# A change to a kernel

A Trainium2 kernel in raw Bass. Each change is traced through the code before it is run; then its result is given, and at the end why.

## The inputs

The reference program's inputs, by name, type and shape:

~~~text
x: float32 [1, 512, 512]
ctx_1024: float32 [1, 8192, 512]
itok_BxS_0_4095: int32 [1, 512]
itok_BxS2_1_4095: int32 [1, 8192]
L0_xattn_W_q: float32 [512, 512]
L0_xattn_b_q: float32 [512]
L0_xattn_W_kv: float32 [512, 1024]
L0_xattn_b_kv: float32 [1024]
L0_xattn_W_o: float32 [512, 512]
L0_xattn_b_o: float32 [512]
L0_attn_w_qkv: float32 [512, 1536]
L0_attn_w_o: float32 [512, 512]
L0_attn_log_scale: float32 [16]
L0_ffn_router_w: float32 [32, 512]
L0_ffn_router_bias: float32 [32]
L0_ffn_gate_w: float32 [32, 128, 512]
L0_ffn_up_w: float32 [32, 128, 512]
L0_ffn_down_w: float32 [32, 512, 128]
L0_ffn_sgate_w: float32 [512, 512]
L0_ffn_sup_w: float32 [512, 512]
L0_ffn_sdown_w: float32 [512, 512]
~~~

## The kernel

This version passes the check below. Parts that the changes do not touch are left out, as marked.

~~~python
# ... lines 1 to 3 stand in the diff
import concourse.bass as bass
from concourse import mybir
F32 = mybir.dt.float32
F32R = mybir.dt.float32r
I32 = mybir.dt.int32
ALU = mybir.AluOpType
ACT = mybir.ActivationFunctionType
AX = mybir.AxisListType.X
T = 512
D = 512
NKEY = 8192
NCH = 16
NE = 36
SCALE = 1.0 / math.sqrt(32.0)
EPS = 1e-5
MAGIC = 12582912.0
INV2PI = 0.15915494309189535
P2A = 6.28125
P2B = 0.0019353071795864769
HALF_PI = 1.5707963267948966
NEG = -1.0e30
class Engine:
    def __init__(self, e, sem):
        self.e, self.sem, self.n, self.seen = e, sem, 0, {}
    def wait(self, *marks):
        for m in marks:
            if m is None:
                continue
            if isinstance(m, list):
                self.wait(*m)
                continue
            sem, value = m
            if self.seen.get(id(sem), 0) < value:
                self.e.wait_ge(sem, value)
                self.seen[id(sem)] = value
    def sig(self, ins):
        self.n += 1
        ins.then_inc(self.sem, 1)
        return (self.sem, self.n)
    def last(self):
        return (self.sem, self.n) if self.n else None
# ... lines 45 to 52 left out
def build(nc, A, out):
    top = ExitStack()
    with top:
        def sem(name):
            return top.enter_context(nc.semaphore(name))
        PE = Engine(nc.tensor, sem("pe_done"))
        DV = Engine(nc.vector, sem("dve_done"))
        AC = Engine(nc.scalar, sem("act_done"))
        PL = Engine(nc.gpsimd, sem("pool_done"))
        SP = Engine(nc.sync, sem("sp_done"))
        lanes = []
        def lane(name):
            lanes.append(Lane(sem(name)))
# ... lines 66 to 71 left out
        def barrier(but=()):
            marks = [x.last() for x in (PE, DV, AC, PL)] + [(l.sem, l.n) for l in lanes if l.n and l not in but]
            for x in (PE, DV, AC, PL, SP):
                x.wait(marks)
        def split(src, hi, lo, ready, free=None, lo_engine=None):
            AC.wait(ready, free)
            m = AC.sig(nc.scalar.copy(hi, src))
            x = lo_engine or DV
            x.wait(ready, free, m)
            return x.sig(x.e.tensor_tensor(lo, src, hi.bitcast(F32), ALU.subtract))
        def mm3(o, lh, ll, rh, rl, nk, first=True, last=True, between=None):
            for k in range(nk):
                for i, (a_, b_) in enumerate(((lh, rh), (lh, rl), (ll, rh))):
                    ins = nc.tensor.matmul(o, a_(k), b_(k), start=first and k + i == 0,
                                           stop=last and k == nk - 1 and i == 2)
# ... lines 87 to 94 left out
        PS = top.enter_context(nc.psum_tensor("PS", [128, 8, 512], F32))
        base, sbp = stack()
        ident = sbp("ident", [128, 128])
        cst = sbp("cst", [128, 48])
        ones = sbp("ones", [128, 32])
        X = sbp("X", [128, 4, 512])
        st6 = sbp("st6", [128, 4, 6])
        mv = sbp("mv", [128, 4, 2])
        rstd = sbp("rstd", [128, 4])
        epst = sbp("epst", [128, 1])
        hpi = sbp("hpi", [128, 1])
# ... lines 106 to 111 left out
        t_const = l_c.dma(SP, ident[:, :], A["c_ident"])
        t_const = l_c.dma(SP, cst[:, :], A["cst"])
        t_ones = DV.sig(nc.vector.memset(ones[:, :], 1.0))
        DV.sig(nc.vector.memset(hpi[:, :], HALF_PI))
        t_eps = DV.sig(nc.vector.memset(epst[:, :], EPS))
        def warm(n, bank):
            for i in range(n):
                nc.tensor.matmul(PS[:, bank, 0:128], ident[:, :], ident[:, :], start=True, stop=True)
        def normalize(src, xn, t, ready):
            DV.wait(ready)
            m = DV.sig(nc.vector.bn_stats(st6[:, t, :], src[:, t, :]))
            DV.wait(m)
            m = DV.sig(nc.vector.bn_aggr(mv[:, t, :], st6[:, t, :]))
            AC.wait(m, t_eps)
            m = AC.sig(nc.scalar.activation(rstd[:, t:t + 1], mv[:, t, 1:2], ACT.Sqrt, bias=epst[:, 0:1]))
            DV.wait(m)
            m = DV.sig(nc.vector.reciprocal(rstd[:, t:t + 1], rstd[:, t:t + 1]))
            DV.wait(m)
            return DV.sig(nc.vector.tensor_scalar(xn[:, t, :], src[:, t, :], mv[:, t, 0:1], rstd[:, t:t + 1],
                                                  ALU.subtract, ALU.mult))
        def transpose_tile(xn, hT, lT, t, ready):
            PE.wait(ready, t_const)
            for c in range(4):
                ins = nc.tensor.transpose(PS[:, 4 + t, c * 128:(c + 1) * 128], xn[:, t, c * 128:(c + 1) * 128], ident[:, :])
            cols = slice(t * 128, (t + 1) * 128)
            return split(PS[:, 4 + t, :].rearrange("p (c n) -> p c n", c=4), hT[:, :, cols], lT[:, :, cols], PE.sig(ins))
        def transpose_split(blk, hT, lT, ready, free=None):
            PE.wait(ready, t_const, free)
            tr = []
            for c in range(4):
                for t in range(4):
                    ins = nc.tensor.transpose(PS[:, c, t * 128:(t + 1) * 128], blk(t, c), ident[:, :])
                tr.append(PE.sig(ins))
            done = []
            for c in range(4):
                done.append(split(PS[:, c, :], hT[:, c, :], lT[:, c, :], tr[c], free))
            return done
        cross, sbc = stack()
        nm = sbc("nm", [128, 16, 4])
        R = [sbc(f"R{i}", [128, 4, 512], F32R) for i in range(4)]
        cs2 = sbc("cs2", [128, 2, 4, 512])
        W0 = [sbc(f"W0{i}", [128, 4, 512]) for i in range(2)]
        o3 = sbc("o3", [128, 512])
# ... lines 155 to 159 left out
        kh = [x_[:, :, 0:512] for x_ in khd]
# ... lines 161 to 169 left out
        def write_parts(q, ln, parts, first=0):
            for i, p_ in enumerate(parts):
                m_ = ln.dma(q, qscr[first + i], p_[:, :, :])
            return m_
        def Qs(p_, ix, cols=slice(0, 512)):
            x_ = (Wh, Wl)[ix // 8]
            o_ = ix % 8 * 512
            return x_[p_, o_ // 1024, o_ % 1024 + cols.start:o_ % 1024 + cols.stop]
        s1b, sbx = stack()
        y = [sbx(f"y{i}", [128, 4, 512]) for i in range(1)]
        yh, yl = R[0:2], R[2:4]
        kr = [sbx(f"kr{i}", [128, 4, 512]) for i in range(2)]
        ks, vo = W0[0], [W0[1]]
        cs = [sbx(f"cs{i}", [128, 2, 512]) for i in range(2)]
        ang, nn = [cs2[:, i, :, :].rearrange("p a b -> p (a b)")[:, 0:1536] for i in range(2)]
        cosv = sbx("cosv", [128, 1536])
        sinv = sbx("sinv", [128, 1536])
        wq, wk, wv, xn, qsw = ks, vo[0], kr[1], qe, cs2[:, 0, :, :]
# ... lines 188 to 226 left out
        for part in (P2A, P2B):
# ... lines 228 to 248 left out
        def cosines():
            AC.wait(opening["abs"], t_eps)
# ... lines 251 to 258 left out
        def layer_norm():
            AC.wait(t_st, t_eps)
# ... lines 261 to 271 left out
        def query_input():
            PE.wait(opening["xn"])
            for t in range(4):
                for c in range(4):
                    ins = nc.tensor.transpose(PS[:, t, c * 128:(c + 1) * 128], xn[:, t, c * 128:(c + 1) * 128], ident[:, :])
                cols = slice(t * 128, (t + 1) * 128)
# ... lines 278 to 291 left out
        def rotate_query(g):
            z, x_ = qsw[:, g, :], qe[:, g, :]
# ... lines 294 to 316 left out
        halves = [(i + 16) % 32 for i in range(32)]
        maxfree, cycle, half = [None] * 3, [0], {}
        bank = [0, [None, None]]
# ... lines 320 to 326 left out
        def load_y(c):
            if c < NCH:
                SP.wait(yhm.get(c - 1), ylm.get(c - 1))
                yin[c] = load_input(c)
        def load_cs(c):
            if c < NCH:
                SP.wait(ropes.get((c - 2, 3)))
# ... lines 334 to 336 left out
        def y_high(c, k):
            AC.wait(yin[c], k_use.get(c - 2))
            yhm[c] = AC.sig(nc.scalar.copy(yh[c % 2][:, k, :], y[0][:, k, :]))
        def y_low(c):
            E = PL if c > 1 else DV
            E.wait(yin[c], k_use.get(c - 2), yhm[c])
# ... lines 343 to 345 left out
        def rope(c, g):
            x, z, ct = kr[c % 2][:, g, :], ks[:, g, :], cs[c % 2]
            DV.wait(kev[c][g], opening["wq"], ropes.get((c - 1, g)))
# ... lines 349 to 355 left out
            E.wait(ropes[c, g], max_last.get(c - 2))
# ... lines 357 to 359 left out
        def key_high(c, g):
            x_ = khd[c % 2]
            AC.wait(ropes[c, g], max_last.get(c - 2), kh_out.get(c - 2))
            khm[c, g] = AC.sig(nc.scalar.copy(x_[:, g, 0:512], kr[c % 2][:, g, :]))
        def key_low(c):
            PL.wait(PL.last(), khm[c, 3], kl_out.get(c - 1), k_use[-1])
# ... lines 366 to 371 left out
        def score_pairs(c, g, qp, which, left, right):
            for t in range(2):
                qt = 2 * qp + t
                for hd in range(4):
                    rows = slice(32 * hd, 32 * hd + 32)
# ... lines 377 to 385 left out
        def larger(c, g, qp, hp, i, b, *marks):
            DV.wait(*marks)
            for j in range(2):
                for t in range(2):
                    m = DV.sig(nc.vector.tensor_tensor_reduce(
                        out=rel[i][:, j, t, :], in0=PS[:, 2 * b + j, t * 256:(t + 1) * 256], in1=rel[i][:, j, t, :],
                        scale=1.0, scalar=NEG, op0=ALU.add, op1=ALU.max,
                        accum_out=mpart[:, 4 * (2 * hp + j) + g, 2 * qp + t, c:c + 1]))
# ... lines 394 to 428 left out
        def maxima_out(g):
            DV.wait(DV.last())
            t_nmg[g] = DV.sig(nc.vector.tensor_reduce(nm[:, g:16:4, :], mpart[:, g:16:4, :, :], AX, ALU.max, negate=True))
        def maxima_rows(g):
            b = 7 if g else 6
            PE.wait(t_nmg[g], bank[1][0], nm_free.get(g - 1))
# ... lines 435 to 445 left out
        def load_k(n):
            g, c, i = n // NCH, n % NCH, n % 3
            if n < NB:
                SP.wait(qk_use.get(n - 3))
# ... lines 450 to 452 left out
        def load_v(n):
            g, c, i = n // NCH, n % NCH, n % 3
            if n < NB:
                SP.wait(pv_use.get(n - 3))
                vin[n] = l_v[i].dma(SP, vt[i], vscr[g, c].rearrange("p (j n) -> p j n", j=4))
        def first_keys():
# ... lines 459 to 463 left out
            PL.wait(PL.last(), max_last[NCH - 2], kh_out[NCH - 2])
            t_k1.append(PL.sig(nc.gpsimd.memset(kp[0][96:97, :, :].bitcast(F32), 1.0)))
        def second_keys():
# ... lines 467 to 470 left out
            PL.wait(PL.last(), kl_out[NCH - 1])
# ... lines 472 to 516 left out
        for c, u in order:
            kev.setdefault(c, [])
            if True:
# ... lines 520 to 542 left out
                if u < 4:
                    AC.wait(kl_m.get(c - 2))
                    m = AC.sig(nc.scalar.activation(kr[c % 2][:, u, :], PS[:, 6 + b, :], ACT.Identity,
                                                    bias=cst[:, 12 + u:13 + u]))
                    kev[c].append(m)
                else:
                    AC.wait(v_out.get(c - 1))
# ... lines 550 to 563 left out
        PL.wait(PL.last(), max_last[NCH - 1], kh_out[NCH - 1])
        t_k1.append(PL.sig(nc.gpsimd.memset(kp[2][96:97, :, :].bitcast(F32), 1.0)))
# ... lines 566 to 570 left out
        acc = [W0, [sb2(f"acc1{i}", [128, 4, 512]) for i in range(2)]]
# ... lines 572 to 575 left out
        on = [sb2("on0", [128, 512]), o3]
        bo = sb2("bo", [128, 512])
        load_k(2)
        t_pos = l_a.dma(SP, n2[:, :], A["c_pos"].to_broadcast([128, 512]))
        t_wo = l_w.dma(SP, acc[1][0][:, :, :], A["wo_x"].rearrange("(k p) n -> p k n", p=128))
        def angle_steps():
            ts, tt = nc.gpsimd.tensor_scalar, nc.gpsimd.tensor_tensor
            yield lambda: ts(pr2[:, :], n2[:, :], cst[:, 2:3], None, ALU.mult)
            for g in range(4):
                a = cs2[:, 1, g, :]
                yield lambda: ts(a, pr2[:, :], ex[:, g:g + 1], None, ALU.mult)
                yield lambda: ts(n2[:, :], a, INV2PI, MAGIC, ALU.mult, ALU.add)
                yield lambda: ts(n2[:, :], n2[:, :], MAGIC, None, ALU.subtract)
                for part in (P2A, P2B):
                    yield lambda: ts(tm2[:, :], n2[:, :], part, None, ALU.mult)
                    yield lambda: tt(a, a, tm2[:, :], ALU.subtract)
                yield lambda: ts(a, a, 3.1415925, -3.1415925, ALU.min, ALU.max)
        PL.wait(t_pos, t_ex)
        steps = angle_steps()
        def angle_step(after):
            for step in itertools.islice(steps, 1):
                PL.wait(PL.last(), after)
                PL.sig(step())
# ... lines 599 to 609 left out
        def denominators(g):
            PE.wait(accm[64 * g + 62], accm[64 * g + 61])
            for i in range(2):
                for hd in range(4):
                    ins = nc.tensor.matmul(PS[32 * hd:32 * hd + 32, 7, :], ones[:, :], acc[g % 2][i][:, hd, :],
                                           start=False, stop=i == 1)
            accfree[g % 2] = final[g] = PE.sig(ins)
        def outputs(g):
            DV.wait(final[g])
            m_ = DV.sig(nc.vector.reciprocal(rec[:, :], DEN))
# ... lines 620 to 622 left out
            m_ = DV.sig(nc.vector.tensor_tensor(o[:, :], o[:, :], rec[:, :], ALU.mult))
            t_ots[g] = m_
            return free
        def output_parts(g):
            o = on[g % 2]
            AC.wait(t_ots[g])
            h_ = AC.sig(nc.scalar.activation(R[0][:, g, :], o[:, :], ACT.Identity, bias=cst[:, 16 + g:17 + g]))
            DV.wait(h_)
            t_ots[g] = DV.sig(nc.vector.scalar_tensor_tensor(R[1][:, g, :], o[:, :], cst[:, 16 + g:17 + g],
                                                             R[0][:, g, :].bitcast(F32), ALU.add, ALU.subtract))
        t_ots = {}
        onm = {}
        def scores(p):
            s, pr = p // 2, p % 2
            n, j = s // 4, s % 4
            g = s // 64
            b = p % 3
            PE.wait(kin[n], t_k1[n % 3], spfree[b], t_qst[g], t_qmx[g])
            for i in range(2):
                hd = 2 * pr + i
                ins = nc.tensor.matmul(PS[:, 2 * b + i, :], kp[n % 3][0:97, hd, j * 128:(j + 1) * 128],
                                       Qs(slice(0, 97), 4 * hd + g), start=True, stop=True)
            m = PE.sig(ins)
            if j == 3:
                qk_use[n] = m
            AC.wait(m, Pfree.get(s - 4), accm.get(s - 4))
            expm[s, pr] = spfree[b] = AC.sig(nc.scalar.activation(
                P[s % 4][:, 2 * pr:2 * pr + 2, :], PS[:, 2 * b:2 * b + 2, :], ACT.Exp, scale=SCALE))
        def add_up(s):
# ... lines 652 to 658 left out
            if nth < 2:
                DV.wait(accfree[g % 2], t_wos if g == 1 else None)
                accm[s] = DV.sig(nc.vector.tensor_copy(a[:, :, :], P[s % 4][:, :, :]))
            else:
                DV.wait(accm[before])
                accm[s] = DV.sig(nc.vector.tensor_tensor(a[:, :, :], a[:, :, :], P[s % 4][:, :, :], ALU.add))
        def values(z):
            n, j = z // 4, z % 4
            g, kt = z // 64, z % 64
            PE.wait(vin[n], expm[z, 0], expm[z, 1])
            if kt == 0:
                PE.wait(onm.get(g - 1))
            for hd in range(4):
                ins = nc.tensor.matmul(PS[32 * hd:32 * hd + 32, 6, :], vt[n % 3][:, j, 32 * hd:32 * hd + 32],
                                       P[z % 4][:, hd, :], start=kt == 0, stop=kt == 63)
            if kt == 63:
                m = PE.sig(ins)
                AC.wait(m)
                AC.wait(t_ots.get(g - 2))
                onm[g] = AC.sig(nc.scalar.copy(on[g % 2][:, :], O))
            if on_pe(kt):
                if kt == 7:
                    PE.wait(dfree)
                for hd in range(4):
                    ins = nc.tensor.matmul(PS[32 * hd:32 * hd + 32, 7, :], ones[:, :], P[z % 4][:, hd, :],
                                           start=kt == 7, stop=False)
            Pfree[z] = pv_use[n] = PE.sig(ins)
            if j == 3:
                load_k(n + 3)
                load_v(n + 3)
                if n < 3:
                    load_queries(n + 1)
                    load_rows(n + 1)
        queue, turn = [], 0
        t_bo = l_c.dma(SP, bo[:, :], A["b_o"].to_broadcast([128, 512]))
        l_qw = lane("l_qw")
        qw = {}
        def after_step(s_):
            if 128 <= s_ < 144 and s_ % 4 == 1:
                PL.wait(t_bo, expm[s_, 1])
                PL.sig(nc.gpsimd.tensor_tensor(X[:, s_ % 16 // 4, :], X[:, s_ % 16 // 4, :], bo[:, :], ALU.add))
            if s_ == 200:
                SP.wait(accfree[0])
                for i in range(2):
                    qw["in"] = l_qw.dma(SP, W0[i][:, :, :],
                                        A["w_qkv"].rearrange("(k p) n -> p k n", p=128)[:, :, i * 512:(i + 1) * 512])
            if s_ == 232:
                AC.wait(PL.last())
                t_abs.append(AC.sig(nc.scalar.activation(cs2[:, 0, :, :], cs2[:, 1, :, :], ACT.Abs)))
        t_abs = []
        for p in range(2 * total):
            scores(p)
            if p % 2:
                add_up(p // 2)
                queue.append(p // 2)
                if p // 2 % 5 == 4 and p // 2 > 20:
                    angle_step(expm[p // 2, 1])
                if p // 2 in (2, 3, 4):
                    maxima_rows(p // 2 - 1)
                after_step(p // 2)
                if p // 2 == 8:
                    t_wos = split(acc[1][0][:, :, :], R[2][:, :, :], R[3][:, :, :], t_wo, None, PL)
            if p % 3 < 2:
                continue
            turn += 1
            for _ in range(1 + (turn % 2 == 0)):
                if len(queue) > 2:
                    z = queue.pop(0)
                    values(z)
                    if z >= 64 and z % 64 == 1:
                        denominators(z // 64 - 1)
                    if z >= 64 and z % 64 == 2:
                        dfree = outputs(z // 64 - 1)
                    if z >= 64 and z % 64 == 6:
# ... lines 733 to 743 stand in the diff
        s2.close()
        two.close()
        me, sbe = stack()
        W = [sbe(f"We{i}", [128, 1536]) for i in range(3)]
        l_e = [lane(f"l_e{i}") for i in range(3)]
        rw = sbe("rw", [128, 4, 32])
        rwh = sbe("rwh", [128, 4, 32], F32R)
        rwl = sbe("rwl", [128, 4, 32], F32R)
        rb = sbe("rb", [128, 32])
        sq, sbq = stack()
# ... lines 754 to 769 stand in the diff
        t_vw = lane("l_vw").dma(SP, at_[:, :, :], wqkv[:, :, 1024:1536])
        l_m = lane("l_m")
        t_mask = l_m.dma(SP, mask[:, :], A["c_mask"])
        l_r = lane("l_router")
        l_r.dma(SP, rw[:, :, :], A["router_w"].rearrange("(k p) n -> p k n", p=128))
        t_rw = l_r.dma(SP, rb[:, :], A["router_b"].to_broadcast([128, 32]))
        wh, wl = ws[0] + [R[2]], ws[1] + [R[3]]
        def out_products(qt, o, ks_, first, last):
            for k in ks_:
                for i, (a_, b_) in enumerate(((0, 2), (0, 3), (1, 2))):
# ... lines 780 to 814 stand in the diff
        t_o3 = DV.sig(nc.vector.scalar_tensor_tensor(R[1][:, 3, :], o3[:, :], cst[:, 19:20], R[0][:, 3, :].bitcast(F32),
                                                     ALU.add, ALU.subtract))
        for qt in range(4):
            out_products(qt, PS[:, qt, :], (0, 1, 2), True, False)
        PE.wait(a, t_o3)
        t_out1 = [PE.sig(out_products(qt, PS[:, qt, :], (3,), False, True)) for qt in range(4)]
        def low_parts(part, src, hi_mark):
            for k in range(4):
                PL.wait(hi_mark)
                m_ = PL.sig(nc.gpsimd.tensor_tensor(wl[part][:, k, :], src[:, k, :], wh[part][:, k, :].bitcast(F32),
                                                    ALU.subtract))
            return m_
# ... lines 827 to 833 stand in the diff
        t_vws = low_parts(2, at_, m_vw)
        t_wsplit = [t_qws, t_kws, t_vws]
        SP.wait(t_qws)
        t_wo = lane("l_o").dma(SP, W0[0][:, :, :], A["w_o"].rearrange("(k p) n -> p k n", p=128))
        for e in range(3):
# ... lines 839 to 1021 stand in the diff
        xh3, xl3 = R[0], R[1]
        lgT = sbm("lgT", [32, 512])
        lg = sbm("lg", [128, 4, 32])
        sc = sbm("sc", [128, 4, 32])
        m8 = sbm("m8", [128, 4, 8])
        col = sbm("col", [128, 4, 4])
        rp = sbm("rp", [128, 4, 32])
        wT = sbm("wT", [NE, 512])
        Eh = [sbm(f"Eh{i}", [128, 1536], F32R) for i in range(4)]
        El = [sbm(f"El{i}", [128, 1536], F32R) for i in range(4)]
        wb = [sbm(f"wb{i}", [128, 512]) for i in range(3)]
        sg = [sbm(f"sg{i}", [128, 512]) for i in range(2)]
        hf_ = [sbm(f"hf{i}", [128, 512]) for i in range(2)]
        hh = [sbm(f"hh{i}", [128, 512], F32R) for i in range(2)]
        hl_ = [sbm(f"hl{i}", [128, 512], F32R) for i in range(2)]
        l_wb = [lane(f"l_wb{i}") for i in range(3)]
        win, wbin, es, dn, hm, sgm, um = {}, {}, {}, {}, {}, {}, {}
        def load_e(e):
            if e >= NE:
                return
            SP.wait(es.get(e - 3))
            win[e] = l_e[e % 3].dma(SP, W[e % 3][:, :], A["w_e"][e])
        def load_wb(e):
            if e >= NE:
                return
            SP.wait(hm.get(e - 3))
            wbin[e] = l_wb[e % 3].dma(SP, wb[e % 3][:, :], wscr[e:e + 1, :].to_broadcast([128, 512]))
        def split_e(e):
            if e < NE:
                es[e] = split(W[e % 3][:, :], Eh[e % 4][:, :], El[e % 4][:, :], win[e], dn.get(e - 4), PL)
        for e in range(3):
            win[e] = (l_e[e].sem, l_e[e].n)
        t_wT0 = PL.sig(nc.gpsimd.memset(wT[:, :], 1.0))
        PE.wait(t_rws, t_xT)
        m = PE.sig(mm3(PS[0:32, 0, :], lambda k: rwh[:, k, :], lambda k: rwl[:, k, :],
# ... lines 1057 to 1059 left out
        m = AC.sig(nc.scalar.copy(lgT[:, :], PS[0:32, 0, :]))
        split_e(1)
        PE.wait(m)
        for t in range(4):
            ins = nc.tensor.transpose(PS[:, 1, t * 32:(t + 1) * 32], lgT[:, t * 128:(t + 1) * 128], ident[0:32, 0:32])
        m = PE.sig(ins)
        DV.wait(m)
        for t in range(4):
            m = DV.sig(nc.vector.tensor_tensor(lg[:, t, :], PS[:, 1, t * 32:(t + 1) * 32], rb[:, :], ALU.add))
        DV.wait(m)
        m = DV.sig(nc.vector.tensor_reduce(col[:, :, 0], lg[:, :, :], AX, ALU.max, negate=True))
        AC.wait(m)
        for t in range(4):
            m = AC.sig(nc.scalar.activation(sc[:, t, :], lg[:, t, :], ACT.Exp, bias=col[:, t, 0:1],
                                            accum_out=col[:, t, 1:2]))
        DV.wait(m)
        m = DV.sig(nc.vector.reciprocal(col[:, :, 2], col[:, :, 1]))
        DV.wait(m)
        for t in range(4):
            m = DV.sig(nc.vector.tensor_scalar(sc[:, t, :], sc[:, t, :], col[:, t, 2:3], None, ALU.mult))
# ... lines 1080 to 1083 left out
        m = DV.sig(nc.vector.tensor_reduce(col[:, :, 3], m8[:, :, 0:4], AX, ALU.add))
# ... lines 1085 to 1087 left out
        m = DV.sig(nc.vector.reciprocal(col[:, :, 1], col[:, :, 3]))
# ... lines 1089 to 1095 left out
        m = DV.sig(nc.vector.tensor_tensor(rp[:, :, :], rp[:, :, :], sc[:, :, :], ALU.mult))
        DV.wait(m)
        for t in range(4):
            m = DV.sig(nc.vector.tensor_scalar(rp[:, t, :], rp[:, t, :], col[:, t, 1:2], None, ALU.mult))
        t_rp = m
        def weights_out():
            PE.wait(t_rp)
            for t in range(4):
                ins = nc.tensor.transpose(PS[0:32, 0, t * 128:(t + 1) * 128], rp[:, t, :], ident[:, :])
            m = PE.sig(ins)
            AC.wait(m, t_wT0)
            m = AC.sig(nc.scalar.copy(wT[0:32, :], PS[0:32, 0, :]))
# ... lines 1108 to 1110 left out
        PE.wait(t_xT)
        def weigh(e):
            x = hf_[e % 2][:, :]
            DV.wait(um[e], wbin[e])
            m_ = DV.sig(nc.vector.tensor_tensor(x, x, wb[e % 3][:, :], ALU.mult))
            hm[e] = split(x, hh[e % 2][:, :], hl_[e % 2][:, :], m_, dn.get(e - 2))
        for e in range(NE + 2):
            if e < NE:
# ... lines 1119 to 1123 left out
                for i in range(2):
                    PE.wait(um.get(e - 2))
# ... lines 1126 to 1129 left out
                    marks.append(PE.sig(ins))
# ... lines 1131 to 1135 left out
                AC.wait(marks[0], hm.get(e - 2))
                sgm[e] = AC.sig(nc.scalar.activation(sg[e % 2][:, :], G, ACT.Silu))
                DV.wait(sgm[e], marks[1], hm.get(e - 2))
                um[e] = DV.sig(nc.vector.tensor_tensor(hf_[e % 2][:, :], sg[e % 2][:, :], U, ALU.mult))
# ... lines 1140 to 1143 left out
            if e >= 2:
# ... lines 1145 to 1147 left out
                for t in range(4):
                    ins = mm3(PS[:, t, :], lambda k: hh[z % 2][:, t * 128:(t + 1) * 128],
                              lambda k: hl_[z % 2][:, t * 128:(t + 1) * 128], lambda k: H, lambda k: L, 1,
                              first=z == 0, last=z == NE - 1)
                dn[z] = PE.sig(ins)
        DV.wait(dn[NE - 1])
        for t in range(4):
            m = DV.sig(nc.vector.tensor_tensor(X[:, t, :], X[:, t, :], PS[:, t, :], ALU.add))
        SP.wait(m)
        l_out = lane("l_out")
        t_out = l_out.dma(SP, out.rearrange("o (t p) d -> p (o t) d", p=128), X[:, :, :])
        SP.wait([(l.sem, l.n) for l in lanes if l.n])
# ... lines 1160 to 1164 left out
def kernel(**inputs):
    import numpy as np
    import concourse.bacc as _bacc
    from concourse import mybir as _mybir
    from concourse.bass_utils import run_bass_kernel_spmd as _run
    I = {k: np.asarray(v) for k, v in inputs.items()}
# ... lines 1171 to 1183 left out
    cols = np.concatenate([perm, 512 + perm, 1024 + np.arange(512)])
    ar["w_qkv"] = np.ascontiguousarray(I["L0_attn_w_qkv"][:, cols])
# ... lines 1186 to 1192 left out
    cst = np.zeros((128, 48), f)
    cst[:, 0] = invf[p % 16]
    cst[:, 2] = inv2[p % 16]
    cst[:, 3] = invf[p % 16]
    cst[:, 20] = np.where(p % 32 < 16, -1.0, 1.0)
    for g in range(4):
        cst[:, 4 + g] = I["L0_attn_log_scale"][4 * g + p // 32]
        cst[:, 8 + g] = I["L0_xattn_b_q"][perm_x[128 * g + p]]
        cst[:, 12 + g] = I["L0_xattn_b_kv"][perm_x[128 * g + p]]
# ... lines 1202 to 1224 left out
    for name, a in ar.items():
        a = np.ascontiguousarray(a)
        feed["in_" + name] = a
        A[name] = nc.dram_tensor("in_" + name, a.shape, _mybir.dt.from_np(a.dtype), kind="ExternalInput").ap()
# ... lines 1229 to 1232 left out
~~~

## The check

Each version is built for the chip and then run in the instruction-level simulator with its race detector on. The run must end, and the outputs must be finite and agree with the reference within bounds. A version can fail by a data race, a semaphore race, a deadlock, NaN or inf, wrong values, a read of memory that it has not written, or a refusal by the build. The simulator fills memory that was never written with NaN and refuses most reads of bytes that still belong to an earlier tile.

## Change 1, to the kernel above

~~~diff
--- before.py
+++ after.py
@@ -1,3 +1,5 @@
+import collections
+import functools
 import itertools
 import math
 from contextlib import ExitStack
@@ -733,11 +735,6 @@
                         output_parts(z // 64 - 1)
         for z in queue:
             values(z)
-        AC.wait(PL.last(), t_eps)
-        m = t_abs[0]
-        t_sin = AC.sig(nc.scalar.activation(cs2[:, 1, :, :], cs2[:, 1, :, :], ACT.Sin, scale=cst[:, 20:21]))
-        AC.wait(m)
-        t_cs2 = AC.sig(nc.scalar.activation(cs2[:, 0, :, :], cs2[:, 0, :, :], ACT.Sin, scale=-1.0, bias=hpi[:, 0:1]))
         denominators(3)
         PE.wait(expm[total - 1, 0], expm[total - 1, 1])
         barrier()
@@ -754,16 +751,16 @@
         V2 = sbq("V2", [128, 4, 512])
         xn2 = V2
         qk = [sbq(f"qk{i}", [128, 4, 512]) for i in range(2)]
-        QKh = [sbq(f"QKh{i}", [128, 4, 512], F32R) for i in range(2)]
         swp = [sbq(f"swp{i}", [128, 512]) for i in range(2)]
         idr = sbq("idr", [128, 128], F32R)
-        onr = sbq("onr", [128, 128], F32R)
         mask = sbq("mask", [128, 256])
-        mkr = sbq("mkr", [128, 256], F32R)
-        mxz = [sbq(f"mxz{i}", [128, 4, 128]) for i in range(2)]
-        nmz = [sbq(f"nmz{i}", [128, 512], F32R) for i in range(2)]
-        Pt = [sbq(f"Pt{i}", [128, 4, 512]) for i in range(2)]
-        dn_ = [sbq(f"dn{i}", [128, 512]) for i in range(2)]
+        mkr = sbq("mkr", [128, 128], F32R)
+        nmx = sbq("nmx", [128, 64])
+        den = sbq("den", [128, 64])
+        recx = sbq("recx", [128, 512])
+        rt = [sbq(f"rt{i}", [128, 512]) for i in range(2)]
+        P2 = [sbq(f"P2{i}", [128, 4, 512]) for i in range(2)]
+        PT = [sbq(f"PT{j}", [128, 4, 512 - 128 * j]) for j in range(4)]
         at_ = sbq("at", [128, 4, 512])
         ws = [[sbq(f"w{p_}{x_}", [128, 4, 512], F32R) for p_ in "qk"] for x_ in "hl"]
         wqkv = A["w_qkv"].rearrange("(k p) n -> p k n", p=128)
@@ -780,35 +777,34 @@
                     ins = nc.tensor.matmul(o, R[a_][:, k, qt * 128:(qt + 1) * 128], R[b_][:, k, :],
                                            start=first and k == ks_[0] and i == 0, stop=last and k == ks_[-1] and i == 2)
             return ins
-        def norm_tiles(o, ready, xn, hT, lT, fill):
-            done = []
-            for p_ in range(2):
-                for qt in (2 * p_, 2 * p_ + 1):
-                    DV.wait(ready[qt])
-                    m_ = DV.sig(nc.vector.tensor_tensor(X[:, qt, :], X[:, qt, :], o[qt], ALU.add))
-                    DV.wait(m_)
-                    m_ = DV.sig(nc.vector.bn_stats(st6[:, qt, :], X[:, qt, :]))
-                    DV.wait(m_)
-                    m_ = DV.sig(nc.vector.bn_aggr(mv[:, qt, :], st6[:, qt, :]))
-                r_ = rstd[:, 2 * p_:2 * p_ + 2]
-                AC.wait(m_, t_eps)
-                m_ = AC.sig(nc.scalar.activation(r_, mv[:, 2 * p_:2 * p_ + 2, 1], ACT.Sqrt, bias=epst[:, 0:1]))
+        def norm_tiles(o, ready, xn, hT, lT, spare):
+            for qt in range(4):
+                DV.wait(ready[qt])
+                m_ = DV.sig(nc.vector.tensor_tensor(X[:, qt, :], X[:, qt, :], o[qt], ALU.add))
                 DV.wait(m_)
-                m_ = DV.sig(nc.vector.reciprocal(r_, r_))
+                m_ = DV.sig(nc.vector.bn_stats(st6[:, qt, :], X[:, qt, :]))
                 DV.wait(m_)
-                for qt in (2 * p_, 2 * p_ + 1):
-                    m_ = DV.sig(nc.vector.tensor_scalar(xn[:, qt, :], X[:, qt, :], mv[:, qt, 0:1], rstd[:, qt:qt + 1],
-                                                        ALU.subtract, ALU.mult))
-                    fill(qt)
-                    done.append(transpose_tile(xn, hT, lT, qt, m_))
-            return done
+                m_ = DV.sig(nc.vector.bn_aggr(mv[:, qt, :], st6[:, qt, :]))
+            AC.wait(m_, t_eps)
+            m_ = AC.sig(nc.scalar.activation(rstd[:, :], mv[:, :, 1], ACT.Sqrt, bias=epst[:, 0:1]))
+            DV.wait(m_)
+            m_ = DV.sig(nc.vector.reciprocal(rstd[:, :], rstd[:, :]))
+            DV.wait(m_)
+            scaled = [DV.sig(nc.vector.tensor_scalar(xn[:, qt, :], X[:, qt, :], mv[:, qt, 0:1], rstd[:, qt:qt + 1],
+                                                     ALU.subtract, ALU.mult)) for qt in range(4)]
+            for _ in range(18):
+                nc.tensor.matmul(PS[:, spare, :], hT[:, 0, 0:128], hT[:, 0, :], start=True, stop=True)
+            return [transpose_tile(xn, hT, lT, qt, scaled[qt]) for qt in range(4)]
+        AC.wait(t_abs, PL.last(), t_eps)
+        t_sin = AC.sig(nc.scalar.activation(cs2[:, 1, :, :], cs2[:, 1, :, :], ACT.Sin, scale=cst[:, 20:21]))
+        t_cs2 = AC.sig(nc.scalar.activation(cs2[:, 0, :, :], cs2[:, 0, :, :], ACT.Sin, scale=-1.0, bias=hpi[:, 0:1]))
         m = DV.sig(nc.vector.reciprocal(rec3[:, :], DEN))
         DV.wait(m)
         m = DV.sig(nc.vector.tensor_tensor(o3[:, :], o3[:, :], rec3[:, :], ALU.mult))
+        AC.wait(m)
+        a = AC.sig(nc.scalar.activation(R[0][:, 3, :], o3[:, :], ACT.Identity, bias=cst[:, 19:20]))
         AC.wait(qw["in"])
         m_qw = AC.sig(nc.scalar.copy(wh[0][:, :, :], W0[0][:, :, :]))
-        AC.wait(m)
-        a = AC.sig(nc.scalar.activation(R[0][:, 3, :], o3[:, :], ACT.Identity, bias=cst[:, 19:20]))
         m_kw = AC.sig(nc.scalar.copy(wh[1][:, :, :], W0[1][:, :, :]))
         AC.sig(nc.scalar.activation(dmy[:, 0:1], epst[:, 0:1], ACT.Sqrt))
         DV.wait(a)
@@ -827,7 +823,7 @@
         DV.wait(m_qw)
         t_qws = DV.sig(nc.vector.tensor_tensor(wl[0][:, :, :], W0[0][:, :, :], wh[0][:, :, :].bitcast(F32), ALU.subtract))
         t_kws = low_parts(1, W0[1], m_kw)
-        t_xT = norm_tiles([PS[:, qt, :] for qt in range(4)], t_out1, xn2, R[0], R[1], lambda t: warm(5, 4 + t))
+        t_xT = norm_tiles([PS[:, qt, :] for qt in range(4)], t_out1, xn2, R[0], R[1], 4)
         AC.wait(t_vw, t_out1)
         m_vw = AC.sig(nc.scalar.copy(wh[2][:, :, :], at_[:, :, :]))
         PL.wait(t_out1)
@@ -839,183 +835,161 @@
             l_e[e].dma(SP, W[e][:, :], A["w_e"][e])
         AC.wait(t_const)
         AC.sig(nc.scalar.copy(idr[:, :], ident[:, :]))
-        AC.sig(nc.scalar.activation(onr[:, :], ident[:, :], ACT.Identity, scale=0.0, bias=1.0))
         AC.wait(t_mask)
-        t_mkr = AC.sig(nc.scalar.copy(mkr[:, :], mask[:, :]))
-        for i in range(2):
-            t_mxz = PL.sig(nc.gpsimd.memset(mxz[i][:, :, :], 0.0))
+        t_mkr = AC.sig(nc.scalar.copy(mkr[:, :], mask[:, 0:128]))
         rows = [slice(32 * hd, 32 * hd + 32) for hd in range(4)]
-        evq, rot, hi, evv, kdone = {}, {}, {}, {}, {}
-        pbank, nproj = [t_out1[0], t_out1[1]], [0]
+        evq, rot, kdone = {}, {}, {}
+        free2, turn2 = [t_out1[0], t_out1[1]], [0]
+        def next_bank():
+            turn2[0] += 1
+            PE.wait(free2[turn2[0] % 2])
+            return turn2[0] % 2
+        def projection(part, u):
+            PE.wait(t_wsplit[part], t_xT)
+            b = next_bank()
+            cols = slice(u * 128, (u + 1) * 128)
+            for n in range(12):
+                k, i = n // 3, n % 3
+                if part < 2:
+                    l_, r_ = ((wh, 0), (wh, 1), (wl, 0))[i]
+                    ins = nc.tensor.matmul(PS[:, b, :], l_[part][:, k, cols], R[r_][:, k, :], start=n == 0, stop=n == 11)
+                else:
+                    l_, r_ = ((0, wh), (0, wl), (1, wh))[i]
+                    ins = nc.tensor.matmul(PS[:, b, :], R[l_][:, k, cols], r_[2][:, k, :], start=n == 0, stop=n == 11)
+            kdone[part, u] = m_ = PE.sig(ins)
+            AC.wait(m_)
+            if part == 0:
+                ins = nc.scalar.mul(qk[0][:, u, :], PS[:, b, :], SCALE)
+            else:
+                ins = nc.scalar.copy((qk[1] if part == 1 else V2)[:, u, :], PS[:, b, :])
+            free2[b] = evq[part, u] = AC.sig(ins)
         def rotate(part, g):
             x, z = qk[part][:, g, :], swp[part][:, :]
             DV.wait(evq[part, g], rot.get((part, g - 1)), t_sin, t_cs2)
-            a_ = DV.sig(nc.vector.stream_shuffle(z, x, halves))
-            DV.wait(a_)
+            m_ = DV.sig(nc.vector.stream_shuffle(z, x, halves))
+            DV.wait(m_)
             a_ = DV.sig(nc.vector.tensor_tensor(x, x, cs2[:, 0, g, :], ALU.mult))
             b_ = DV.sig(nc.vector.tensor_tensor(z, z, cs2[:, 1, g, :], ALU.mult))
             DV.wait(a_, b_)
             rot[part, g] = DV.sig(nc.vector.tensor_tensor(x, x, z, ALU.add))
-        def high(part, g):
-            AC.wait(rot[part, g])
-            hi[part, g] = AC.sig(nc.scalar.copy(QKh[part][:, g, :], qk[part][:, g, :]))
-        def projection(part, u):
-            b = nproj[0] % 2
-            nproj[0] += 1
-            o = PS[:, b, :]
-            for n in range(12):
-                k, i = n // 3, n % 3
-                if n == 0:
-                    PE.wait(pbank[b], t_wsplit[part], t_xT)
-                cols = slice(u * 128, (u + 1) * 128)
-                if part < 2:
-                    l_, r_ = ((wh, 0), (wh, 1), (wl, 0))[i]
-                    ins = nc.tensor.matmul(o, l_[part][:, k, cols], R[r_][:, k, :], start=n == 0, stop=n == 11)
-                else:
-                    l_, r_ = ((0, wh), (0, wl), (1, wh))[i]
-                    ins = nc.tensor.matmul(o, R[l_][:, k, cols], r_[2][:, k, :], start=n == 0, stop=n == 11)
-                if n < 11:
-                    yield
-            kdone[part, u] = m_ = PE.sig(ins)
-            AC.wait(m_)
-            if part == 0:
-                ins = nc.scalar.mul(qk[0][:, u, :], o, SCALE)
-            else:
-                ins = nc.scalar.copy((qk[1] if part == 1 else V2)[:, u, :], o)
-            pbank[b] = evq[part, u] = AC.sig(ins)
-            if part < 2:
-                rotate(part, u)
-            yield
-        ring = [1, 2]
-        pairfree = {0: None, 1: None, 2: None}
-        mred, t_nmt, t_nmz, st_use = {}, {}, {}, {}
-        def take_pair():
-            ring.append(ring.pop(0))
-            return ring[-1]
-        def row_maxima(g, qt, hp):
-            b = take_pair()
-            w = 128 * (qt + 1)
-            PE.wait(hi[0, g], hi[1, g], pairfree[b], t_mkr)
-            for hd in (2 * hp, 2 * hp + 1):
-                nc.tensor.matmul(PS[:, 2 * b + hd % 2, 0:w], QKh[0][rows[hd], g, qt * 128:(qt + 1) * 128],
-                                 QKh[1][rows[hd], g, 0:w], start=True, stop=False)
-            for hd in (2 * hp, 2 * hp + 1):
-                ins = nc.tensor.matmul(PS[:, 2 * b + hd % 2, w - 128:w], idr[:, :], mkr[:, 0:128], start=False, stop=True)
-            DV.wait(PE.sig(ins), t_nmt.get(g - 2), t_mxz)
-            pairfree[b] = mred[g] = DV.sig(nc.vector.tensor_reduce(
-                mxz[g % 2][:, qt, 64 * hp:64 * hp + 64:32], PS[:, 2 * b:2 * b + 2, 0:w], AX, ALU.max, negate=True))
-        def shifts(g):
-            b = take_pair()
-            PE.wait(mred[g], pairfree[b])
+        tiles = (((3, 0),), ((2, 0),), ((1, 0), (0, 256)))
+        scored, maxed, raised, turned = {}, {}, {}, {}
+        pt_in, pv_done, t_at, t_as = {}, {}, {}, {}
+        def scores(u):
+            g = u // 3
+            PE.wait(rot[0, g], rot[1, g], t_mkr, raised.get(u - 1))
+            for qt, off in tiles[u % 3]:
+                w = 128 * (qt + 1)
+                for hd in range(4):
+                    nc.tensor.matmul(PS[:, 2 + hd, off:off + w], qk[0][rows[hd], g, qt * 128:(qt + 1) * 128],
+                                     qk[1][rows[hd], g, 0:w], start=True, stop=False)
+                for hd in range(4):
+                    ins = nc.tensor.matmul(PS[:, 2 + hd, off + w - 128:off + w], idr[:, :], mkr[:, :],
+                                           start=False, stop=True)
+                    if hd % 2 and qt == tiles[u % 3][-1][0]:
+                        scored[u, hd // 2] = PE.sig(ins)
+        def maxima(u):
+            for hp in range(2):
+                DV.wait(scored[u, hp])
+                for qt, off in tiles[u % 3]:
+                    w = 128 * (qt + 1)
+                    c = 16 * (u // 3) + 4 * qt + 2 * hp
+                    maxed[u, hp] = DV.sig(nc.vector.tensor_reduce(
+                        nmx[:, c:c + 2], PS[:, 2 + 2 * hp:4 + 2 * hp, off:off + w], AX, ALU.max, negate=True))
+        def exponentials(u):
+            AC.wait(turned.get(u - 2))
+            for hd in range(4):
+                AC.wait(maxed[u, hd // 2])
+                for qt, off in tiles[u % 3]:
+                    w = 128 * (qt + 1)
+                    c = 16 * (u // 3) + 4 * qt + hd
+                    raised[u] = AC.sig(nc.scalar.activation(
+                        P2[u % 2][:, hd, off:off + w], PS[:, 2 + hd, off:off + w], ACT.Exp,
+                        bias=nmx[:, c:c + 1], accum_out=den[:, c:c + 1]))
+        def turn_over(u):
+            g, n = u // 3, 0
+            PE.wait(raised[u])
+            for qt, off in tiles[u % 3]:
+                for j in range(qt + 1):
+                    b = next_bank()
+                    for hd in range(4):
+                        ins = nc.tensor.transpose(PS[:, b, 128 * hd:128 * hd + 128],
+                                                  P2[u % 2][:, hd, off + 128 * j:off + 128 * j + 128], ident[:, :])
+                    turned[u] = m_ = PE.sig(ins)
+                    out = PT[j][:, :, 128 * (qt - j):128 * (qt - j) + 128]
+                    src = PS[:, b, :].rearrange("p (h n) -> p h n", h=4)
+                    if n < 2 - u % 3 or n == 0:
+                        AC.wait(m_, pv_done.get(g - 1))
+                        free2[b] = AC.sig(nc.scalar.copy(out, src))
+                    else:
+                        DV.wait(m_, pv_done.get(g - 1))
+                        free2[b] = DV.sig(nc.vector.tensor_copy(out, src))
+                    pt_in.setdefault(g, []).append(free2[b])
+                    n += 1
+        def values(g):
+            PE.wait(pt_in[g], t_at.get(g - 1), [evq[2, j] for j in range(4)])
+            for j in range(4):
+                for hd in range(4):
+                    ins = nc.tensor.matmul(PS[rows[hd], 7, 128 * j:512], V2[:, j, 128 * g + 32 * hd:128 * g + 32 * hd + 32],
+                                           PT[j][:, hd, :], start=j == 0, stop=j == 3)
+            pv_done[g] = PE.sig(ins)
+        def weighted(g):
+            c = slice(16 * g, 16 * g + 16)
+            x_ = recx[:, :]
+            DV.wait(raised[3 * g + 2])
+            m_ = DV.sig(nc.vector.reciprocal(den[:, c], den[:, c]))
+            DV.wait(m_, rx_done.get(g - 1))
+            m_ = DV.sig(nc.vector.tensor_copy(x_.rearrange("p (h o) -> p h o", o=32),
+                                              den[:, c].rearrange("p (h o) -> p h o", o=1).to_broadcast([128, 16, 32])))
+            PE.wait(m_)
+            b = next_bank()
             for qt in range(4):
-                ins = nc.tensor.transpose(PS[:, 2 * b, qt * 128:(qt + 1) * 128], mxz[g % 2][:, qt, :], ident[:, :])
-            t_nmt[g] = PE.sig(ins)
-            AC.wait(t_nmt[g], st_use.get(g - 2))
-            pairfree[b] = t_nmz[g] = AC.sig(nc.scalar.copy(nmz[g % 2][:, :], PS[:, 2 * b, :]))
-        pfree, ex2 = {}, {}
-        def scores(g, j, hp):
-            n, b = 4 * g + j, take_pair()
-            w = 512 - 128 * j
-            PE.wait(t_nmz[g], pairfree[b])
-            heads = (2 * hp, 2 * hp + 1)
-            o = [PS[:, 2 * b + i, 0:w] for i in range(2)]
-            for i, hd in enumerate(heads):
-                nc.tensor.matmul(o[i], qk[1][rows[hd], g, j * 128:(j + 1) * 128], qk[0][rows[hd], g, 128 * j:512],
-                                 start=True, stop=False)
-            for i, hd in enumerate(heads):
-                nc.tensor.matmul(o[i], onr[rows[hd], :], nmz[g % 2][rows[hd], 128 * j:512], start=False, stop=False)
-            for i in range(2):
-                ins = nc.tensor.matmul(o[i][:, 0:128], idr[:, :], mkr[:, 128:256], start=False, stop=True)
-            st_use[g] = m_ = PE.sig(ins)
-            AC.wait(m_, pfree.get(n - 2))
-            pairfree[b] = ex2[n, hp] = AC.sig(nc.scalar.activation(
-                Pt[n % 2][:, 2 * hp:2 * hp + 2, 0:w], PS[:, 2 * b:2 * b + 2, 0:w], ACT.Exp))
-        t_at, oc_free = {}, {}
-        def values(g, j):
-            n = 4 * g + j
-            w = 512 - 128 * j
-            PE.wait(ex2[n, 0], ex2[n, 1], oc_free.get(g - 1), evq[2, j])
-            for hd in range(4):
-                nc.tensor.matmul(PS[rows[hd], 6, 128 * j:512], V2[:, j, 128 * g + 32 * hd:128 * g + 32 * hd + 32],
-                                 Pt[n % 2][:, hd, 0:w], start=j == 0, stop=j == 3)
-            for hd in range(4):
-                ins = nc.tensor.matmul(PS[rows[hd], 7, 128 * j:512], ones[:, :], Pt[n % 2][:, hd, 0:w],
-                                       start=j == 0, stop=j == 3)
-            pfree[n] = m_ = PE.sig(ins)
-            if j == 3:
-                AC.wait(m_, t_at.get(g - 2), t_vws)
-                AC.sig(nc.scalar.copy(at_[:, g, :], PS[:, 6, :]))
-                oc_free[g] = AC.sig(nc.scalar.copy(dn_[g % 2][:, :], PS[:, 7, :]))
-        def weighted(g):
-            DV.wait(oc_free[g])
-            m_ = DV.sig(nc.vector.reciprocal(dn_[g % 2][:, :], dn_[g % 2][:, :]))
-            DV.wait(m_)
-            t_at[g] = DV.sig(nc.vector.tensor_tensor(at_[:, g, :], at_[:, g, :], dn_[g % 2][:, :], ALU.mult))
-        t_as = {}
+                ins = nc.tensor.transpose(PS[:, b, qt * 128:(qt + 1) * 128], x_[:, qt * 128:(qt + 1) * 128], ident[:, :])
+            rx_done[g] = m_ = PE.sig(ins)
+            AC.wait(m_, t_at.get(g - 2))
+            free2[b] = m_ = AC.sig(nc.scalar.copy(rt[g % 2][:, :], PS[:, b, :]))
+            DV.wait(m_, pv_done[g], t_vws)
+            t_at[g] = DV.sig(nc.vector.tensor_tensor(at_[:, g, :], PS[:, 7, :], rt[g % 2][:, :], ALU.mult))
+        rx_done = {}
         def attention_parts(g):
-            t_as[g] = split(at_[:, g, :], R[0][:, g, :], R[1][:, g, :], t_at[g], [kdone[2, 3], kdone[0, 3], kdone[1, 3]])
-        def run(steps, n=None):
-            for _ in itertools.islice(steps, n):
-                pass
-        for u in range(2):
-            run(projection(0, u))
-        for u in range(2):
-            run(projection(1, u))
-            high(0, u)
-        high(1, 0)
-        fill = itertools.chain.from_iterable(projection(2, u) for u in range(4))
-        run(fill, 24)
-        high(1, 1)
-        for qt in (3, 2, 1, 0):
-            for hp in range(2):
-                row_maxima(0, qt, hp)
-                run(fill, 3)
-        run(fill)
-        maxima_order = [(qt, hp) for qt in (3, 2, 1, 0) for hp in range(2)]
+            t_as[g] = split(at_[:, g, :], R[0][:, g, :], R[1][:, g, :], t_at[g], kdone[2, 3])
+        def finish(u):
+            turn_over(u)
+            if u % 3 == 2:
+                values(u // 3)
+                weighted(u // 3)
+                if u // 3:
+                    attention_parts(u // 3 - 1)
         for g in range(4):
-            fill = itertools.chain.from_iterable(projection(p_, g + 2) for p_ in range(2) if g < 2)
-            run(fill, 6)
-            shifts(g)
-            run(fill, 3)
-            mx = list(maxima_order) if g < 3 else []
-            sc_ = [(j, hp) for j in range(4) for hp in range(2)]
-            if g == 2:
-                ring.append(0)
-                pairfree[0] = pbank
-            ready = 0
-            for i, (j, hp) in enumerate(sc_):
-                scores(g, j, hp)
-                if mx:
-                    row_maxima(g + 1, *mx.pop(0))
-                run(fill, 2)
-                if i % 2 and j:
-                    values(g, j - 1)
-            run(fill)
-            values(g, 3)
-            if g < 2:
-                high(0, g + 2)
-                high(1, g + 2)
-            weighted(g)
-            if g == 1:
-                for g_ in range(2):
-                    attention_parts(g_)
-            if g == 0:
+            for part in range(2):
+                projection(part, g)
+                rotate(part, g)
+        t_wos = []
+        for u in range(12):
+            scores(u)
+            if u < 4:
+                projection(2, u)
+            maxima(u)
+            if u:
+                finish(u - 1)
+            exponentials(u)
+            if 3 < u < 8:
+                k = u - 4
                 AC.wait(t_wo, kdone[2, 3])
-                m_ = AC.sig(nc.scalar.copy(R[2][:, :, :], W0[0][:, :, :]))
-                PL.wait(kdone[2, 3])
-                t_wos = low_parts(2, W0[0], m_)
-            if g == 2:
-                attention_parts(2)
-                t_rws = split(rw[:, :, :], rwh[:, :, :], rwl[:, :, :], t_rw)
+                m_ = AC.sig(nc.scalar.copy(R[2][:, k, :], W0[0][:, k, :]))
+                PL.wait(m_)
+                t_wos.append(PL.sig(nc.gpsimd.tensor_tensor(R[3][:, k, :], W0[0][:, k, :], R[2][:, k, :].bitcast(F32),
+                                                            ALU.subtract)))
         AC.sig(nc.scalar.activation(dmy[:, 1:2], epst[:, 0:1], ACT.Sqrt))
+        finish(11)
         attention_parts(3)
-        PE.wait([t_as[g_] for g_ in range(3)], t_wos, [pairfree[b] for b in range(3)])
+        PE.wait([t_as[g_] for g_ in range(3)], t_wos, raised[11])
         for qt in range(4):
-            out_products(qt, PS[:, qt, :], (0, 1, 2), True, False)
+            out_products(qt, PS[:, 2 + qt, :], (0, 1, 2), True, False)
         PE.wait(t_as[3])
-        t_out2 = [PE.sig(out_products(qt, PS[:, qt, :], (3,), False, True)) for qt in range(4)]
-        PE.wait(oc_free[3])
-        t_xT = norm_tiles([PS[:, qt, :] for qt in range(4)], t_out2, xn2, R[0], R[1], lambda t: warm(5, 4 + t))
+        t_out2 = [PE.sig(out_products(qt, PS[:, 2 + qt, :], (3,), False, True)) for qt in range(4)]
+        t_rws = split(rw[:, :, :], rwh[:, :, :], rwl[:, :, :], t_rw)
+        t_xT = norm_tiles([PS[:, 2 + qt, :] for qt in range(4)], t_out2, xn2, R[0], R[1], 0)
         barrier(l_e)
         sq.close()
         mo, sbm = stack()
~~~

### Trace

1. Hunks in order.
- Imports `collections`, `functools`; neither name is used in the printed lines.
- The two Sin activations on `cs2` leave the spot before `denominators(3)` and reappear after `barrier()`.
- Tiles: `QKh`, `onr`, `mxz`, `nmz`, `Pt`, `dn_` go; `nmx`, `den`, `recx`, `rt`, `P2`, `PT` come; `mkr` shrinks to 128 columns.
- `norm_tiles` works on all four tiles together and gets 18 filler matmuls in bank `spare` (4, later 0).
- The AC copy into `R[0][:, 3, :]` moves ahead of the `qw` copy.
- Attention is rewritten: scores in banks 2 to 5, `next_bank` over banks 0 and 1, values in bank 7, output products in banks 2 to 5.

2. Space. Removed per partition: 16384 + 512 + 512 + 4096 + 4096 + 16384 + 4096 = 46080 bytes. Added: `nmx` 256, `den` 256, `recx` 2048, `rt` 4096, `P2` 16384, `PT` 4·4·(512+384+256+128) = 20480, total 43520. The stack shrinks.

3. Moved Sin. `AC.wait(t_abs, PL.last(), t_eps)`: `t_abs` is a list with the mark from `s_ == 232`, and `wait` recurses into lists. The angle generator has 1 + 4·8 = 33 steps, taken at s = 24, 29, ..., 184, before 232. `cs2` comes from `sbc`, whose stack the printed `s2.close()` and `two.close()` do not name, and `rotate` used it there before. `rotate` waits `t_sin, t_cs2`. In order.

4. `norm_tiles`, first call. DV adds, stats and aggregates are chained by waits; one Sqrt reads `mv[:, :, 1]`, [128,4], and waits the last aggregate. All `scaled` follow the reciprocal wait. Do the fillers race? They read `R[0][:, 0, :]`, whose next writer is the AC copy in `split`, which waits a transpose mark later on PE; the Trainium skill's TensorE page says matmuls complete in program order. Bank 4 has had no reader since the barrier, and the transposes into it follow on PE.

5. `projection`. It waits `t_wsplit` and `t_xT`; the latter covers the DV adds out of banks 0 to 3 and the AC/DV reads of banks 4 to 7. First trip: `turn2` = 1, bank 1; then bank 0, then 1 again after `evq[0,0]`. V2 is first overwritten by AC after `kdone[2,0]`, later on PE than the xn2 transposes. `swp[part]` reuse is held by `rot[part, g-1]`.

6. `scores(u)`. u=0: qt=3, w=512, `rows[hd]` to bank 2+hd, so score matmuls of different row tiles never share a bank. The mask lands at 384:512. u=2: qt=1 at 0:256, then qt=0 at 256:384. Does the second `start=True` spoil the first group? The PSUM page says `first_mm` clears bits and leaves data; the qt=1 group has already had its mask matmul. Closed. Reuse of banks 2 to 5 waits `raised[u-1]`, the last AC read, itself after both `maxed`.

7. Bank sharing between readers. `scored[u,0]` fires after the hd=1 mask of the last qt; DV then reads banks 2,3 while PE writes 4,5. AC reads bank 2+hd only after `maxed[u, hd//2]`, so DV and AC stay on different pairs. `maxed` keeps the last qt's mark, and DV is in order, so the qt=1 columns are ready too.

8. Columns. Maxima write 16g+4qt+2hp and its neighbour; exponentials read 16g+4qt+hd: identical. `den` gets all 16 columns of g over three units; `raised[3g+2]` covers them. `accum_out` into a never-cleared column: the router's Exp with `accum_out=col[:, t, 1:2]` has the same form and its printed reader divides by that one sum. The mask used is `mask[:, 0:128]`, the query-by-key one that the row maxima took. The lines that fill it are not shown, but the diagonal block here has the same query-by-key orientation, so whether its size is enough to zero the exponential is not settled by print.

9. `turn_over`. u=0: j=0..3 into `PT[j]` at 128(3-j), ending exactly at the widths 512, 384, 256, 128. u=1 fills 128(2-j), u=2 fills (1,0), (1,1), (0,0): ten blocks, all of PT, before `values(0)`. Sources lie in P2 columns off+128j inside w. P2[u%2] overwrite waits `turned[u-2]`, made in iteration u-1. PT overwrite waits `pv_done[g-1]`, on both the AC and DV branches. Banks 0/1 wait `free2`.

10. `values(0)` runs in iteration 3 after `projection(2,3)`, so `evq[2,3]` exists. Each head writes its own quadrant of bank 7, j=0 with start over 512 columns, then 384, 256, 128. Bank 7 reuse waits `t_at[g-1]`. Shapes agree: V2 [128,32], PT[j] [128, 512-128j].

11. `weighted`. `recx` column 32(4qt+hd)+o = 128qt+32hd+o; after transposing, row 32hd+o, column 128qt+q: the right head and query. `recx` reuse waits `rx_done[g-1]`, `rt` waits `t_at[g-2]`, and `at_` waits `t_vws`, which followed the AC read. The DV multiply has one PSUM input. The broadcast of `den` to [128, 16, 32] is a zero step in a free dimension, legal for a read.

12. R reuse. `attention_parts` writes R[0], R[1] after `kdone[2,3]`, the last projection. R[2] waits `t_wo, kdone[2,3]` at u=4..7; PL writes R[3] after `m_`, which carries that wait through AC. `PE.wait` on all of `t_wos` and on `t_as[0]` to `t_as[2]` precedes the products of k = 0, 1, 2, and `PE.wait(t_as[3])` precedes those of k = 3.

13. Deadlock? Every wait names a mark already emitted: `raised[11]` before `finish(11)`, `pt_in[g]` before `values(g)`. Emission order is thus a valid order for all queues.

14. Second norm. Products go to 2 to 5 after `raised[11]`. Filler bank 0: its last evacuations, on AC or DV, precede `t_at[3]` and so `t_as[3]`, which PE waited. Transposes into 4 to 7 wait `scaled[0]`, after all four DV adds; bank 7's last reader was `t_at[3]`. V2 rewrite by DV follows its wait on `pv_done[3]`. The removed `oc_free[3]` wait is thereby covered.

15. Weighing. No certain fault was found. The riskiest new access is the DV/AC pair on banks 2 to 5 against the next unit's scores, closed by `raised.get(u - 1)` and `maxed[u, hd // 2]`. Remaining doubt lies in the unseen mask values and in AP handling. The forecast is a pass.

Verdict before the run: it passes the check (chance of passing: 87 in 100).

### Result

The version passed the check. It also gave the right result on a Trainium2 chip.

## Why change 1 passed

A near version failed with a data race:

~~~text
PsumBankConflict: PSUM bank conflict (core 0): DVE READ(PS) and the earlier PE WRITE(PS) both use PSUM bank 2, partitions 0-31, and nothing orders them: the earlier instruction is PE instruction #6144 and engine DVE is only synchronized with PE instructions through #6141.
Prior Instruction I-14153 :  PE Matmult out=[dt.float32@PS_set+1280:[[4096, 128], [1, 128]]] in=[dt.float32@qk1_set:[[2048, 32], [1, 128]], dt.float32@qk0_set:[[2048, 32], [1, 128]]] start_tensor_calc=True stop_tensor_calc=False tile_size=(32, 128) tile_position=(0, 0) 
[cut]
~~~

From that version to this one:

~~~diff
--- before.py
+++ after.py
@@ -887,21 +887,21 @@
                     ins = nc.tensor.matmul(PS[:, 2 + hd, off + w - 128:off + w], idr[:, :], mkr[:, :],
                                            start=False, stop=True)
-                    if hd % 2:
-                        scored[u, qt, hd // 2] = PE.sig(ins)
+                    if hd % 2 and qt == tiles[u % 3][-1][0]:
+                        scored[u, hd // 2] = PE.sig(ins)
         def maxima(u):
-            for qt, off in tiles[u % 3]:
-                w = 128 * (qt + 1)
-                for hp in range(2):
-                    DV.wait(scored[u, qt, hp])
+            for hp in range(2):
+                DV.wait(scored[u, hp])
+                for qt, off in tiles[u % 3]:
+                    w = 128 * (qt + 1)
                     c = 16 * (u // 3) + 4 * qt + 2 * hp
-                    maxed[u, qt, hp] = DV.sig(nc.vector.tensor_reduce(
+                    maxed[u, hp] = DV.sig(nc.vector.tensor_reduce(
                         nmx[:, c:c + 2], PS[:, 2 + 2 * hp:4 + 2 * hp, off:off + w], AX, ALU.max, negate=True))
         def exponentials(u):
             AC.wait(turned.get(u - 2))
-            for qt, off in tiles[u % 3]:
-                w = 128 * (qt + 1)
-                for hd in range(4):
+            for hd in range(4):
+                AC.wait(maxed[u, hd // 2])
+                for qt, off in tiles[u % 3]:
+                    w = 128 * (qt + 1)
                     c = 16 * (u // 3) + 4 * qt + hd
-                    AC.wait(maxed[u, qt, hd // 2])
                     raised[u] = AC.sig(nc.scalar.activation(
                         P2[u % 2][:, hd, off:off + w], PS[:, 2 + hd, off:off + w], ACT.Exp,
~~~

The tightest place is `u % 3 == 2`. `tiles` then puts qt=1 at columns 0:256 and qt=0 at 256:384 of the same banks 2 to 5.

The near version signalled `scored[u, qt, hd // 2]` for each query tile. DVE could therefore begin the qt=1 `tensor_reduce` on banks 2 and 3 while PE wrote the qt=0 scores there. The message shows this pair. `PS_set+1280` is bank 2, column 256, with 128 columns. DVE is synchronized only through PE #6141, and the write is #6144. By the printed issue order #6141 is likely the qt=1 mask matmul of hd=1, followed by the masks of hd=2 and hd=3 and then the first qt=0 score.

The rule comes from the message and the PSUM page: order is needed by bank and quadrant, and disjoint columns do not help.

Here `if hd % 2 and qt == tiles[u % 3][-1][0]` signals a pair of banks after its last write of the unit, and `DV.wait(scored[u, hp])` precedes both reductions.

`exponentials` changed likewise: `AC.wait(maxed[u, hd // 2])` now names the last reduction of the pair. In the near version ScalarE could likely read bank 2 for qt=1 while DVE reduced qt=0 there; the message does not reach that pair. PE's next unit waits `raised.get(u - 1)`.

The trace in hindsight. The forecast was right, and step 7 decided it: `scored` fires after the mask "of the last qt", so DVE reads banks 2 and 3 while PE is in 4 and 5, and `maxed` keeps ScalarE off the pair DVE is reading. Step 6 adds the reuse wait on `raised[u-1]`.

Recounted: 46080 bytes removed, 43520 added, 33 angle steps ending at s=184, ten blocks in `PT`.

Step 8 rested on left-out lines for the mask contents and, for `accum_out` into uncleared `den` columns, on likeness to the router's use. Step 4 leaned on `DEN`, whose definition is left out. The pass in the simulator and the right result on the chip settle the mask and `den` doubts for this case.

To carry over. When several score tiles are packed into one PSUM bank and quadrant and consumed by another engine, check that the mark the reader waits on follows the last write there, or that any later write waits for the reader, and that a second reader on a different engine waits for the first reader's last access there, whatever columns each touches.
